# Attention probabilities: normalisation, fp16 hi/lo split and transposition path rebuilt around a DMA transpose

A Trainium2 kernel in raw Bass, reviewed for correctness before it was run.

## The reference

~~~python
import numpy as np
import jax
import jax.numpy as jnp
def _softmax(x, axis=-1):
    return jax.nn.softmax(x, axis=axis)
def _gelu(x):
    return jax.nn.gelu(x, approximate=True)
def _silu(x):
    return jax.nn.silu(x)
def _sigmoid(x):
    return jax.nn.sigmoid(x)
def _layernorm(x, axis=-1, eps=1e-05):
    m = jnp.mean(x, axis=axis, keepdims=True)
    v = jnp.var(x, axis=axis, keepdims=True)
    return (x - m) / jnp.sqrt(v + eps)
def _scatter_add(tgt, idx, src, axis=0):
    return tgt.at[idx].add(src)
def _segment_sum(src, seg, n):
    return jax.ops.segment_sum(src, seg, n)
kernel_name = 'mk_xattn_ffn_d1_seqx_r4_da533d'
def setup_inputs(seed: int=0):
    np.random.seed(seed)
    _w = jnp.asarray
    def _rec_inputs():
        import jax
        import jax.numpy as jnp
        _rk = jax.random.key(seed)
        x = -0.0003929 + 0.9999 * jax.random.normal(jax.random.fold_in(_rk, 1), (16, 256, 512), jnp.float32)
        _lenS = 256 - jax.random.randint(jax.random.fold_in(_rk, 7), (16,), 0, max(1, 256 // 4) + 1, jnp.int32)
        _lenS2 = 256 - jax.random.randint(jax.random.fold_in(_rk, 8), (16,), 0, max(1, 256 // 4) + 1, jnp.int32)
        _ctx_1024P = jax.random.normal(jax.random.fold_in(_rk, 11), (16, 16, 256), jnp.float32)
        _ctx_1024c = jax.random.dirichlet(jax.random.fold_in(_rk, 511), 0.3 * jnp.ones((16,), jnp.float32), (16, 256))
        _ctx_1024t = jnp.einsum('bsk,bkd->bsd', _ctx_1024c, _ctx_1024P)
        _ctx_1024t = _ctx_1024t * jax.lax.rsqrt(jnp.mean(jnp.square(_ctx_1024t)) + 1e-12) * 0.953939
        ctx_1024 = -0.000494167 + 1.00018 * (_ctx_1024t + 0.3 * jax.random.normal(jax.random.fold_in(_rk, 611), (16, 256, 256), jnp.float32))
        _validS = jnp.arange(256)[None, :] < _lenS[:, None]
        _validS2 = jnp.arange(256)[None, :] < _lenS2[:, None]
        _causal = jnp.tril(jnp.ones((256, 256), dtype=bool))
        mask_BxS2_bf1 = jnp.ones((16, 256), dtype=bool)
        return (x, ctx_1024, mask_BxS2_bf1)
    x, ctx_1024, mask_BxS2_bf1 = _rec_inputs()
    def _L0_xattn_setup():
        import jax, jax.numpy as jnp
        import numpy as np
        N_HEADS = 16
        N_KV_HEADS = 8
        HEAD_DIM = 128
        D_TEXT = 512
        D_VISION = 256
        GROUPS = N_HEADS // N_KV_HEADS
        key = jax.random.key(seed)
        ks = jax.random.split(key, 6)
        B, T_text, T_vis = (4, 512, 144)
        text_hidden = jax.random.normal(ks[0], (B, T_text, D_TEXT), dtype=jnp.float32)
        vision_tokens = jax.random.normal(ks[1], (B, T_vis, D_VISION), dtype=jnp.float32)
        vision_mask = jnp.ones((B, T_vis), dtype=bool)
        s = 0.02
        Wq = jax.random.normal(ks[2], (D_TEXT, N_HEADS * HEAD_DIM), dtype=jnp.float32) * s
        Wk = jax.random.normal(ks[3], (D_VISION, N_KV_HEADS * HEAD_DIM), dtype=jnp.float32) * s
        Wv = jax.random.normal(ks[4], (D_VISION, N_KV_HEADS * HEAD_DIM), dtype=jnp.float32) * s
        Wo = jax.random.normal(ks[5], (N_HEADS * HEAD_DIM, D_TEXT), dtype=jnp.float32) * s
        return {'text_hidden': text_hidden, 'vision_tokens': vision_tokens, 'vision_mask': vision_mask, 'Wq': Wq, 'Wk': Wk, 'Wv': Wv, 'Wo': Wo}
    _L0_xattn_all = _L0_xattn_setup()
    _L0_xattn_in = {k: v for k, v in _L0_xattn_all.items() if k in ('Wq', 'Wk', 'Wv', 'Wo')}
    del _L0_xattn_all
    def _L0_ffn_setup():
        import jax, jax.numpy as jnp
        import numpy as np
        E = 32
        K = 4
        G = 4
        TG = 2
        H = 512
        F = 256
        FS = 512
        SCALE = 2.0
        B, S = (2, 256)
        N = B * S
        CAP = 2 * (N * K // E)
        def _gate(x, gate_w, gate_bias):
            logits = x @ gate_w.T
            scores = jax.nn.sigmoid(logits)
            sc = scores + gate_bias
            n = x.shape[0]
            grp = sc.reshape(n, G, E // G)
            group_scores = jax.lax.top_k(grp, 2)[0].sum(-1)
            _, gidx = jax.lax.top_k(group_scores, TG)
            gmask = jnp.zeros((n, G), sc.dtype).at[jnp.arange(n)[:, None], gidx].set(1.0)
            smask = jnp.repeat(gmask, E // G, axis=1)
            tmp = jnp.where(smask > 0, sc, 0.0)
            _, topk_idx = jax.lax.top_k(tmp, K)
            topk_w = jnp.take_along_axis(scores, topk_idx, axis=1)
            topk_w = topk_w / (topk_w.sum(-1, keepdims=True) + 1e-20)
            return (topk_idx, topk_w * SCALE)
        def _moe(x, topk_idx, topk_w, w1, w2, w3):
            n = x.shape[0]
            flat_e = topk_idx.reshape(-1)
            oh = jax.nn.one_hot(flat_e, E, dtype=jnp.int32)
            pos = (jnp.cumsum(oh, axis=0) * oh).sum(-1) - 1
            keep = pos < CAP
            slot = jnp.where(keep, pos, CAP)
            x_rep = jnp.repeat(x, K, axis=0)
            buf = jnp.zeros((E, CAP, H), x.dtype).at[flat_e, slot].set(x_rep, mode='drop')
            h = jax.nn.silu(jnp.einsum('ech,ehf->ecf', buf, w1)) * jnp.einsum('ech,ehf->ecf', buf, w3)
            ob = jnp.einsum('ecf,efh->ech', h, w2)
            y = ob[flat_e, jnp.minimum(slot, CAP - 1)]
            y = jnp.where(keep[:, None], y, 0.0)
            return (y.reshape(n, K, H) * topk_w[:, :, None]).sum(1)
        key = jax.random.key(seed)
        ks = jax.random.split(key, 9)
        w = 0.02
        return {'hidden_states': jax.random.normal(ks[0], (B, S, H), jnp.float32), 'gate_w': jax.random.normal(ks[1], (E, H), jnp.float32) * w, 'gate_bias': jax.random.normal(ks[2], (E,), jnp.float32) * w, 'w1': jax.random.normal(ks[3], (E, H, F), jnp.float32) * w, 'w2': jax.random.normal(ks[4], (E, F, H), jnp.float32) * w, 'w3': jax.random.normal(ks[5], (E, H, F), jnp.float32) * w, 'shared_gate': jax.random.normal(ks[6], (H, FS), jnp.float32) * w, 'shared_up': jax.random.normal(ks[7], (H, FS), jnp.float32) * w, 'shared_down': jax.random.normal(ks[8], (FS, H), jnp.float32) * w}
    _L0_ffn_all = _L0_ffn_setup()
    _L0_ffn_in = {k: v for k, v in _L0_ffn_all.items() if k in ('gate_w', 'gate_bias', 'w1', 'w2', 'w3', 'shared_gate', 'shared_up', 'shared_down')}
    del _L0_ffn_all
    return {'x': x, 'ctx_1024': ctx_1024, 'mask_BxS2_bf1': mask_BxS2_bf1, 'L0_xattn_Wq': _L0_xattn_in['Wq'], 'L0_xattn_Wk': _L0_xattn_in['Wk'], 'L0_xattn_Wv': _L0_xattn_in['Wv'], 'L0_xattn_Wo': _L0_xattn_in['Wo'], 'L0_ffn_gate_w': _L0_ffn_in['gate_w'], 'L0_ffn_gate_bias': _L0_ffn_in['gate_bias'], 'L0_ffn_w1': _L0_ffn_in['w1'], 'L0_ffn_w2': _L0_ffn_in['w2'], 'L0_ffn_w3': _L0_ffn_in['w3'], 'L0_ffn_shared_gate': _L0_ffn_in['shared_gate'], 'L0_ffn_shared_up': _L0_ffn_in['shared_up'], 'L0_ffn_shared_down': _L0_ffn_in['shared_down']}
def reference(x, ctx_1024, mask_BxS2_bf1, L0_xattn_Wq, L0_xattn_Wk, L0_xattn_Wv, L0_xattn_Wo, L0_ffn_gate_w, L0_ffn_gate_bias, L0_ffn_w1, L0_ffn_w2, L0_ffn_w3, L0_ffn_shared_gate, L0_ffn_shared_up, L0_ffn_shared_down):
    import jax
    import jax.numpy as jnp
    def _L0_xattn_ref(text_hidden, vision_tokens, vision_mask, Wq, Wk, Wv, Wo):
        import jax, jax.numpy as jnp
        import numpy as np
        N_HEADS = 16
        N_KV_HEADS = 8
        HEAD_DIM = 128
        D_TEXT = 512
        D_VISION = 256
        GROUPS = N_HEADS // N_KV_HEADS
        B, T_text, _ = text_hidden.shape
        T_vis = vision_tokens.shape[1]
        scale = jnp.float32(np.sqrt(HEAD_DIM))
        q = (text_hidden @ Wq).reshape(B, T_text, N_HEADS, HEAD_DIM).transpose(0, 2, 1, 3)
        k = (vision_tokens @ Wk).reshape(B, T_vis, N_KV_HEADS, HEAD_DIM).transpose(0, 2, 1, 3)
        v = (vision_tokens @ Wv).reshape(B, T_vis, N_KV_HEADS, HEAD_DIM).transpose(0, 2, 1, 3)
        k = jnp.repeat(k, GROUPS, axis=1)
        v = jnp.repeat(v, GROUPS, axis=1)
        scores = jnp.einsum('bhtd,bhsd->bhts', q, k) / scale
        mask = vision_mask[:, None, None, :]
        scores = jnp.where(mask, scores, -jnp.inf)
        attn = jax.nn.softmax(scores, axis=-1)
        attn = jnp.nan_to_num(attn, nan=0.0)
        out = jnp.einsum('bhts,bhsd->bhtd', attn, v)
        out = out.transpose(0, 2, 1, 3).reshape(B, T_text, N_HEADS * HEAD_DIM)
        return out @ Wo
    def _L0_ffn_ref(hidden_states, gate_w, gate_bias, w1, w2, w3, shared_gate, shared_up, shared_down):
        import jax, jax.numpy as jnp
        import numpy as np
        E = 32
        K = 4
        G = 4
        TG = 2
        H = 512
        F = 256
        FS = 512
        SCALE = 2.0
        B, S = (2, 256)
        N = B * S
        CAP = 2 * (N * K // E)
        def _gate(x, gate_w, gate_bias):
            logits = x @ gate_w.T
            scores = jax.nn.sigmoid(logits)
            sc = scores + gate_bias
            n = x.shape[0]
            grp = sc.reshape(n, G, E // G)
            group_scores = jax.lax.top_k(grp, 2)[0].sum(-1)
            _, gidx = jax.lax.top_k(group_scores, TG)
            gmask = jnp.zeros((n, G), sc.dtype).at[jnp.arange(n)[:, None], gidx].set(1.0)
            smask = jnp.repeat(gmask, E // G, axis=1)
            tmp = jnp.where(smask > 0, sc, 0.0)
            _, topk_idx = jax.lax.top_k(tmp, K)
            topk_w = jnp.take_along_axis(scores, topk_idx, axis=1)
            topk_w = topk_w / (topk_w.sum(-1, keepdims=True) + 1e-20)
            return (topk_idx, topk_w * SCALE)
        def _moe(x, topk_idx, topk_w, w1, w2, w3):
            n = x.shape[0]
            flat_e = topk_idx.reshape(-1)
            oh = jax.nn.one_hot(flat_e, E, dtype=jnp.int32)
            pos = (jnp.cumsum(oh, axis=0) * oh).sum(-1) - 1
            keep = pos < CAP
            slot = jnp.where(keep, pos, CAP)
            x_rep = jnp.repeat(x, K, axis=0)
            buf = jnp.zeros((E, CAP, H), x.dtype).at[flat_e, slot].set(x_rep, mode='drop')
            h = jax.nn.silu(jnp.einsum('ech,ehf->ecf', buf, w1)) * jnp.einsum('ech,ehf->ecf', buf, w3)
            ob = jnp.einsum('ecf,efh->ech', h, w2)
            y = ob[flat_e, jnp.minimum(slot, CAP - 1)]
            y = jnp.where(keep[:, None], y, 0.0)
            return (y.reshape(n, K, H) * topk_w[:, :, None]).sum(1)
        b, s, h = hidden_states.shape
        x = hidden_states.reshape(-1, h)
        topk_idx, topk_w = _gate(x, gate_w, gate_bias)
        out = _moe(x, topk_idx, topk_w, w1, w2, w3)
        shared = jax.nn.silu(x @ shared_gate) * (x @ shared_up) @ shared_down
        return (out + shared).reshape(b, s, h)
    x = x + _L0_xattn_ref(_layernorm(x, axis=-1), ctx_1024, mask_BxS2_bf1, L0_xattn_Wq, L0_xattn_Wk, L0_xattn_Wv, L0_xattn_Wo)
    x = x + _L0_ffn_ref(_layernorm(x, axis=-1), L0_ffn_gate_w, L0_ffn_gate_bias, L0_ffn_w1, L0_ffn_w2, L0_ffn_w3, L0_ffn_shared_gate, L0_ffn_shared_up, L0_ffn_shared_down)
    return x
_drawn_inputs = setup_inputs
def setup_inputs(seed=0):
    import zlib
    import numpy as np
    out = dict(_drawn_inputs(seed))
    spreads = {}
    factors = {'L0_xattn_Wq': 7.164,
     'L0_xattn_Wk': 7.141,
     'L0_ffn_gate_w': 3.461,
     'L0_ffn_gate_bias': 5.787,
     'L0_ffn_w1': 3.322,
     'L0_ffn_w2': 3.253,
     'L0_ffn_w3': 3.257}
    for name, (base, spread) in spreads.items():
        noise = np.random.default_rng([zlib.crc32(name.encode()), seed]).standard_normal(out[name].shape)
        drawn = base * np.exp(spread * noise) if base else spread * noise
        out[name] = jnp.asarray(drawn.astype(out[name].dtype))
    for name, factor in factors.items():
        out[name] = (out[name] * factor).astype(out[name].dtype)
    return out
~~~

## The kernel before

This version passed the check below.

Parts that the change does not touch are left out, as marked.

~~~python
from collections import deque
from contextlib import ExitStack
import numpy as np
import concourse.bass as bass
import concourse.mybir as mybir
F32, F16, U32, U8 = mybir.dt.float32, mybir.dt.float16, mybir.dt.uint32, mybir.dt.uint8
ALU = mybir.AluOpType
ACT = mybir.ActivationFunctionType
AX = mybir.AxisListType
P = 128
B, T, D = 16, 256, 512
S, DC = 256, 256
HEADS, KV, HD = 16, 8, 128
PAIR = HEADS // KV
E, TOPK, GROUPS, TOPG = 32, 4, 4, 2
F, FS = 256, 512
ROUTE_SCALE = 2.0
CAP = 2 * (2 * 256 * TOPK // E)
N = B * T
EPG = E // GROUPS
TB, SB, KD, KC, FB, FSB = T // P, S // P, D // P, DC // P, F // P, FS // P
TURNS = B * KV
assert CAP == P
W_S = 64.0
X_S = 64.0
C_S = 16.0
V_S = 16.0
P_S = 1024.0
HS_S = 64.0
HE_S = 16.0
MASKED = 1e30
LN_EPS = 1e-5
SCORE_SCALE = 1.0 / float(np.sqrt(np.float32(HD)))
# ... lines 34 to 36 left out
class Queue:
    def __init__(self):
        self.steps, self.seen = [], {}
    def wait(self, *marks):
        for mark in marks:
            if mark is None:
                continue
            signal, value = mark
            if self.seen.get(id(signal), 0) < value:
                self.seen[id(signal)] = value
                self.steps.append(lambda eng, h=signal.handle, v=value: eng.wait_ge(h, v))
    def do(self, build, signal=None, by=1):
        if signal is None:
            self.steps.append(build)
            return None
        self.steps.append(lambda eng, h=signal.handle: build(eng).then_inc(h, by))
        signal.value += by
        return (signal, signal.value)
    def run(self, eng):
        for step in self.steps:
            step(eng)
class Split:
    def __init__(self, hi, lo):
        self.hi, self.lo = hi, lo
    def __getitem__(self, at):
        return Split(self.hi[at], self.lo[at])
def build(nc, x, ctx_t, mask, mask_cols, wq, wk, wv, wo, gate_t, gate_bias, w1, w2, w3,
          shared_gate, shared_up, shared_down, out):
    stack = ExitStack()
    with stack:
        def sbuf(name, shape, dt=F32):
            return stack.enter_context(nc.sbuf_tensor(name, [P] + list(shape), dt))
        def split(name, shape):
            both = sbuf(name, [2] + list(shape), F16)
            if len(shape) == 1:
                return Split(both[:, 0, :], both[:, 1, :])
            return Split(both[:, 0], both[:, 1])
        def signal(name):
            return Signal(stack.enter_context(nc.semaphore(name)))
        xn2_rows = nc.dram_tensor("xn2_rows", (N + CAP, D), F32, kind="Internal").ap()
        slot_table = nc.dram_tensor("slot_table", (CAP * E, 2), U32, kind="Internal").ap()
        sizes = [(KC, KV * HD), (KC, KV * HD), (KD, HEADS * HD), (HEADS, D)]
        attention_w = sbuf("attention_w", [sum(2 * k * n for k, n in sizes)], F16)
        def carve():
            at = 0
            for k, n in sizes:
                yield Split(*(attention_w[:, at + i * k * n:at + (i + 1) * k * n].rearrange("p (k n) -> p k n", k=k)
                              for i in (0, 1)))
                at += 2 * k * n
        wv_s, wk_s, wq_s, wo_s = carve()
        sg_s = split("sg_s", [KD, FS])
        su_s = split("su_s", [KD, FS])
        sd_s = split("sd_s", [FSB, D])
        gate_s = split("gate_s", [KD, E])
        CHUNK = 2048
        weight_in = [sbuf(f"weight_in{n}", [CHUNK]) for n in range(2)]
        x_in = [sbuf(f"x_in{n}", [TB, D]) for n in range(2)]
        normed = sbuf("normed", [TB, D])
        xn_t = [split(f"xn_t{n}", [KD, T]) for n in range(2)]
        ctx_in = sbuf("ctx_in", [KC, S])
        ctx_s = [split(f"ctx_s{n}", [KC, S]) for n in range(2)]
        mask_in = sbuf("mask_in", [S], U8)
        mask_add = [sbuf(f"mask_add{n}", [S]) for n in range(2)]
        mask_cols_in = sbuf("mask_cols_in", [B * SB], U8)
        value_scale = sbuf("value_scale", [B * SB])
        v_s = [split(f"v_s{n}", [SB, KV * HD]) for n in range(2)]
        q_t = split("q_t", [PAIR * T])
        k_t = split("k_t", [S])
        probs = sbuf("probs", [PAIR * TB, S])
        neg_max = sbuf("neg_max", [PAIR * TB])
        prob_sum = sbuf("prob_sum", [PAIR * TB])
        prob_inv = sbuf("prob_inv", [PAIR * TB])
        p_t = split("p_t", [SB, PAIR * T])
        o_t = split("o_t", [PAIR * T])
        stats = sbuf("stats", [TB, 6])
        mean_var = sbuf("mean_var", [TB, 2])
        var_eps = sbuf("var_eps", [TB])
        rstd = sbuf("rstd", [TB])
        minus_half = sbuf("minus_half", [TB])
        x1 = sbuf("x1", [TB, D])
        xn2 = sbuf("xn2", [TB, D])
        xn2_t = split("xn2_t", [KD, T])
        tanh_g = sbuf("tanh_g", [T])
        gated = sbuf("gated", [T])
        hidden = sbuf("hidden", [T])
        h_t = split("h_t", [FSB, T])
        bias_row = sbuf("bias_row", [E])
        exp_neg = sbuf("exp_neg", [TB, E])
        score = sbuf("score", [TB, E])
        biased = sbuf("biased", [TB, E])
        group_top = sbuf("group_top", [TB * GROUPS, 8])
        group_score = sbuf("group_score", [TB, GROUPS])
        beats = sbuf("beats", [TB, GROUPS, GROUPS])
        ties = sbuf("ties", [TB, GROUPS, GROUPS])
        lower = sbuf("lower", [GROUPS, GROUPS])
        group_rank = sbuf("group_rank", [TB, GROUPS])
        top8 = sbuf("top8", [TB, 8])
        top8_at = sbuf("top8_at", [TB, 8], U32)
        chosen = sbuf("chosen", [TB, TOPK])
        expert_no = sbuf("expert_no", [E])
# ... lines 137 to 140 left out
        weight_inv = sbuf("weight_inv", [TB])
        uses = sbuf("uses", [TB, E], F16)
        earlier = sbuf("earlier", [P], F16)
        ones = sbuf("ones", [P], F16)
        taken = sbuf("taken", [E])
        position = sbuf("position", [TB, E])
# ... lines 147 to 149 left out
        entry = [sbuf(f"entry{n}", [TB, TOPK, 2], U32) for n in range(2)]
        ident = sbuf("ident", [P])
        blank = sbuf("blank", [E, 2], U32)
        EW = KD * 2 * F + FB * D
        AHEAD = 3
        expert_in = [attention_w[:, 2 * n * EW:2 * (n + 1) * EW].bitcast(F32) for n in range(AHEAD)]
        expert_w = [Split(attention_w[:, 2 * n * EW:(2 * n + 1) * EW], attention_w[:, (2 * n + 1) * EW:(2 * n + 2) * EW])
                    for n in range(AHEAD, 2 * AHEAD)]
        rows_in = [x_in[0][:, 0, :], x_in[0][:, 1, :], x_in[1][:, 0, :]]
# ... lines 159 to 164 left out
        def bank(name):
            return stack.enter_context(nc.psum_tensor(name, [P, 512], F32))
        ps_score = [bank("ps_score0"), bank("ps_score1")]
        ps_fill = [bank("ps_fill0"), bank("ps_fill1")]
        ps_head = bank("ps_head")
        ps_query = bank("ps_query")
        ps_out = [bank("ps_out0"), bank("ps_out1")]
        bank_free = {}
        sync, pool, act, dve, pe = (Queue() for _ in range(5))
        consts = signal("consts")
        pe_query, pe_key, pe_score, pe_trans = (signal(n) for n in ("pe_query", "pe_key", "pe_score", "pe_trans"))
        pe_head, pe_out, pe_fill = signal("pe_head"), signal("pe_out"), signal("pe_fill")
        act_hi, dve_lo = signal("act_hi"), signal("dve_lo")
        pool_hi = signal("pool_hi")
        dve_max, act_exp, dve_inv, pool_norm = (signal(n) for n in ("dve_max", "act_exp", "dve_inv", "pool_norm"))
        dve_stats, pool_rstd, dve_normed = signal("dve_stats"), signal("pool_rstd"), signal("dve_normed")
        dve_residual, act_fn, dve_glu = signal("dve_residual"), signal("act_fn"), signal("dve_glu")
        dve_route, pool_entry, pool_mask = signal("dve_route"), signal("pool_entry"), signal("pool_mask")
        act_y = signal("act_y")
        in_weight = [signal(f"in_weight{n}") for n in range(2)]
        in_x = [signal(f"in_x{n}") for n in range(2)]
        in_ctx, in_mask, in_const = signal("in_ctx"), signal("in_mask"), signal("in_const")
        out_rows, out_xn2 = signal("out_rows"), signal("out_xn2")
        in_table = signal("in_table")
        scattered = [signal(f"scattered{n}") for n in range(2)]
        gathered = [signal(f"gathered{n}") for n in range(3)]
        in_expert = [signal(f"in_expert{n}") for n in range(AHEAD)]
        added = signal("added")
        out_blank = signal("out_blank")
        mark = {}
        def load(signal_, dst, src, *after):
            sync.wait(*after)
            return sync.do(lambda e: e.dma_start(dst, src), signal_, 16)
        def product(dst, a, b, first, last):
            pe.do(lambda e: e.matmul(dst, a.hi, b.hi, start=first, stop=False))
            pe.do(lambda e: e.matmul(dst, a.hi, b.lo, start=False, stop=False))
            final = lambda e: e.matmul(dst, a.lo, b.hi, start=False, stop=last)
            return final
        def products(dst, pairs, sig=None, first=True, last=True):
            for n, (a, b) in enumerate(pairs):
                final = product(dst, a, b, first and n == 0, last and n == len(pairs) - 1)
                end = n == len(pairs) - 1
                m = pe.do(final, sig if end else None)
            return m
        def split_psum(src, dst, scale, ready, vector_scale=None):
            s = scale if vector_scale is None else vector_scale
            act.wait(ready)
            hi = act.do(lambda e: e.activation(dst.hi, src, ACT.Copy, scale=s), act_hi)
            dve.wait(hi)
            return dve.do(lambda e: e.scalar_tensor_tensor(dst.lo, src, s, dst.hi, ALU.mult, ALU.subtract), dve_lo)
        def split_sbuf(src, dst, scale, ready, free=None):
            pool.wait(ready, free)
            hi = pool.do(lambda e: e.tensor_scalar(dst.hi, src, scale, 1.0, ALU.mult, ALU.mult), pool_hi)
            dve.wait(ready, free, hi)
            return dve.do(lambda e: e.scalar_tensor_tensor(dst.lo, src, scale, dst.hi, ALU.mult, ALU.subtract), dve_lo)
        side = deque()
        def begin(name, pieces):
            side.append((name, pieces))
        def piece():
            if side and next(side[0][1], "end") == "end":
# ... lines 225 to 231 left out
        def constants():
            pool.do(lambda e: e.memset(ident[:, :], 0.0), consts)
            pool.do(lambda e: e.memset(earlier[:, :], 1.0), consts)
            pool.do(lambda e: e.memset(lower[:, :, :], 1.0), consts)
# ... lines 236 to 238 left out
            pool.wait(m)
            pool.do(lambda e: e.affine_select(out=ident[:, :], in_=ident[:, :], compare_op=ALU.not_equal, fill=1.0,
                                              base=0, pattern=[[-1, P]], channel_multiplier=1), consts)
            pool.do(lambda e: e.affine_select(out=earlier[:, :], in_=earlier[:, :], compare_op=ALU.is_gt, fill=0.0,
                                              base=0, pattern=[[1, P]], channel_multiplier=-1), consts)
            pool.do(lambda e: e.affine_select(out=lower[:, :, :], in_=lower[:, :, :], compare_op=ALU.is_gt, fill=0.0,
                                              base=0, pattern=[[1, GROUPS], [-1, GROUPS]], channel_multiplier=0), consts)
            pool.do(lambda e: e.memset(ones[:, :], 1.0), consts)
# ... lines 247 to 250 left out
            mark["consts"] = m
            for q in (pool, dve, pe, act):
                q.wait(m)
            mark["mask_cols"] = load(in_const, mask_cols_in[:, :], mask_cols)
# ... lines 255 to 257 left out
            mark["value_scale"] = dve.do(lambda e: e.tensor_scalar(value_scale[:, :], mask_cols_in[:, :],
                                                                   V_S / (W_S * C_S), None, ALU.mult), dve_route)
            act.wait(mark["value_scale"])
            dve.wait(mark["value_scale"])
        def blank_rows():
# ... lines 263 to 268 left out
        def weight_job(name, dst, src, rows, cols):
            weight_jobs.append((name, dst, src, rows, cols))
        def rows_of(w):
            return w.rearrange("(k p) n -> p k n", p=P)
        def plan_weights():
            weight_job("wk", wk_s, rows_of(wk), KC, KV * HD)
            weight_job(("wq", 0), wq_s[:, :, 0:512], rows_of(wq)[:, :, 0:512], KD, 512)
            weight_job("wv", wv_s, rows_of(wv), KC, KV * HD)
            for c in range(4):
                if c:
# ... lines 279 to 313 left out
        def load_mask(b):
            mark["mask_in", b] = load(in_mask, mask_in[:, :], mask[b:b + 1, :].broadcast_to([P, S]),
                                      mark.get(("mask", b - 1)))
        def prepare_mask(b):
            pool.wait(mark["mask_in", b], mark.get(("max", (b - 1) * KV - 1)))
            mark["mask", b] = pool.do(lambda e: e.tensor_scalar(mask_add[b % 2][:, :], mask_in[:, :], -1.0, MASKED,
                                                                ALU.add, ALU.mult), pool_mask)
        def layer_norm(src, dst, ready, free):
            dve.wait(ready, mark.get("rstd"))
# ... lines 323 to 329 left out
            pool.wait(m, mark.get("normed_last"))
            m = pool.do(lambda e: e.tensor_scalar(var_eps[:, :], mean_var[:, :, 1], LN_EPS, 1.0, ALU.add, ALU.mult), pool_rstd)
            pool.wait(m)
            m = mark["rstd"] = pool.do(lambda e: e.tensor_tensor(rstd[:, :], var_eps[:, :], minus_half[:, :], ALU.pow), pool_rstd)
# ... lines 334 to 336 left out
            for t in range(TB):
                mark["normed_last"] = dve.do(lambda e, t=t: e.tensor_scalar(
                    dst[:, t, :], src[:, t, :], mean_var[:, t, 0:1], rstd[:, t:t + 1], ALU.subtract, ALU.mult), dve_normed)
        def transpose_rows(src, dst, t, ready, free, scale):
            dstb = ps_fill[1]
            pe.wait(ready, bank_free.get("fill1"))
            for k in range(KD):
                m = pe.do(lambda e, k=k: e.transpose(dstb[:, k * P:(k + 1) * P], src[:, t, k * P:(k + 1) * P], ident[:, :]),
                          pe_fill if k == KD - 1 else None)
            act.wait(*free)
            r = split_psum(dstb[:, :].rearrange("p (k t) -> p k t", k=KD), dst[:, :, t * P:(t + 1) * P], scale, m)
            bank_free["fill1"] = r
            return r
        def query(i, h):
            b, g = divmod(i, KV)
            pe.wait(mark["xn_t", b], mark["wq", g // 2], bank_free.get("query"))
            n = (g * PAIR + h) * HD
            m = products(ps_query[:, h * T:(h + 1) * T],
                         [(wq_s[:, k, n:n + HD], xn_t[b % 2][:, k, :]) for k in range(KD)],
                         pe_query if h == PAIR - 1 else None)
            if h < PAIR - 1:
                return
            act.wait(mark.get(("score_pe", i - 1)))
            mark["query_pe", i] = m
            mark["query", i] = bank_free["query"] = split_psum(ps_query[:, :], q_t, 1.0 / (W_S * X_S), m)
        def key(i):
            b, g = divmod(i, KV)
            pe.wait(mark["ctx", b], mark["wk"], bank_free.get("fill0"))
            m = products(ps_fill[0][:, 0:S], [(wk_s[:, k, g * HD:(g + 1) * HD], ctx_s[b % 2][:, k, :]) for k in range(KC)], pe_key)
            mark["key_pe", i] = m
            act.wait(mark.get(("score_pe", i - 1)))
            mark["key", i] = bank_free["fill0"] = split_psum(ps_fill[0][:, 0:S], k_t, 1.0 / (W_S * C_S), m)
        def value(b, half, s):
            cols = slice(half * 512, (half + 1) * 512)
            pe.wait(mark["ctx", b], mark["wv"], bank_free.get("fill1"))
            m = products(ps_fill[1][:, :], [(ctx_s[b % 2][:, k, s * P:(s + 1) * P], wv_s[:, k, cols]) for k in range(KC)], pe_fill)
            act.wait(mark.get(("head_pe", (b - 1) * KV - 1)))
            n = b * SB + s
            mark["value", b, half, s] = bank_free["fill1"] = split_psum(
                ps_fill[1][:, :], v_s[b % 2][:, s, cols], None, m, vector_scale=value_scale[:, n:n + 1])
        def scores(i):
            pe.wait(mark["query", i], mark["key", i], bank_free.get("score"))
            for h in range(PAIR):
                for t in range(TB):
                    c = h * T + t * P
                    m = products(ps_score[h][:, t * S:(t + 1) * S], [(q_t[:, c:c + P], k_t)],
                                 pe_score if t == TB - 1 else None)
                mark["score_pe", i, h] = m
            mark["score_pe", i] = m
        def softmax_exp(i):
            b = i // KV
            dve.wait(mark["mask", b], mark.get(("trans_pe", i - 1)))
            for c in range(PAIR * TB):
                h, t = divmod(c, TB)
                dve.wait(mark["score_pe", i, h])
                m = dve.do(lambda e, c=c, h=h, t=t: e.tensor_tensor_reduce(
                    out=probs[:, c, :], in0=ps_score[h][:, t * S:(t + 1) * S], in1=mask_add[b % 2][:, :],
                    scale=-SCORE_SCALE, scalar=3e38, op0=ALU.add, op1=ALU.min, accum_out=neg_max[:, c:c + 1]), dve_max)
                act.wait(m)
                a = act.do(lambda e, c=c: e.activation(probs[:, c, :], probs[:, c, :], ACT.Exp, bias=neg_max[:, c:c + 1],
                                                       scale=-1.0, accum_out=prob_sum[:, c:c + 1]), act_exp)
            mark["max", i] = bank_free["score"] = m
            mark["exp", i] = a
        def softmax_norm(i):
            dve.wait(mark["exp", i], mark.get(("norm", i - 1)))
            r = dve.do(lambda e: e.reciprocal(prob_inv[:, :], prob_sum[:, :]), dve_inv)
            pool.wait(r)
            for c in range(PAIR * TB):
                m = pool.do(lambda e, c=c: e.tensor_scalar(probs[:, c, :], probs[:, c, :], prob_inv[:, c:c + 1], P_S,
                                                           ALU.mult, ALU.mult), pool_norm)
            mark["norm", i] = m
        def transpose_probs(i):
            pe.wait(mark["norm", i], bank_free.get("fill0"), bank_free.get("fill1"))
            ms = []
            for s in range(SB):
                for c in range(PAIR * TB):
                    m = pe.do(lambda e, s=s, c=c: e.transpose(ps_fill[s][:, c * P:(c + 1) * P], probs[:, c, s * P:(s + 1) * P],
                                                              ident[:, :]), pe_trans if c == PAIR * TB - 1 else None)
                ms.append(m)
            mark["trans_pe", i] = ms[-1]
            act.wait(mark.get(("head_pe", i - 1)))
            for s in range(SB):
                mark["probs", i] = bank_free[f"fill{s}"] = split_psum(ps_fill[s][:, :], p_t[:, s, :], 1.0, ms[s])
        def attend(i):
            b, g = divmod(i, KV)
            pe.wait(mark["probs", i], mark["value", b, g // 4, 0], mark["value", b, g // 4, 1], bank_free.get("head"))
            m = products(ps_head[:, :], [(v_s[b % 2][:, s, g * HD:(g + 1) * HD], p_t[:, s, :]) for s in range(SB)], pe_head)
            mark["head_pe", i] = m
            act.wait(mark.get(("out_pe", i - 1)))
            mark["head", i] = bank_free["head"] = split_psum(ps_head[:, :], o_t, 1.0 / P_S, m)
        def project(i):
            b, g = divmod(i, KV)
            pe.wait(mark["head", i], mark["wo", g // 2], bank_free.get("out") if g == 0 else None)
            for t in range(TB):
                m = products(ps_out[t][:, :], [(o_t[:, h * T + t * P:h * T + (t + 1) * P], wo_s[:, g * PAIR + h, :])
                                               for h in range(PAIR)],
                             pe_out if t == TB - 1 else None, first=g == 0, last=g == KV - 1)
            mark["out_pe", i] = m
        def residual(b):
            dve.wait(mark["out_pe", b * KV + KV - 1], mark["x", b], mark.get(("rows_out", b - 1)))
            for t in range(TB):
                m = dve.do(lambda e, t=t: e.scalar_tensor_tensor(x1[:, t, :], ps_out[t][:, :], 1.0 / (V_S * W_S),
                                                                 x_in[b % 2][:, t, :], ALU.mult, ALU.add), dve_residual)
                mark["x1", b] = bank_free["out"] = m
                yield
        def gate(b):
            pe.wait(mark["xn2_t", b], mark["gate"], bank_free.get("fill1"))
            for t in range(TB):
                m = products(ps_fill[1][:, t * E:(t + 1) * E],
                             [(xn2_t[:, k, t * P:(t + 1) * P], gate_s[:, k, :]) for k in range(KD)],
                             pe_fill if t == TB - 1 else None)
            act.wait(m)
            m = act.do(lambda e: e.activation(exp_neg[:, :, :], ps_fill[1][:, 0:TB * E].rearrange("p (t e) -> p t e", e=E),
                                              ACT.Exp, scale=-1.0 / (W_S * X_S)), act_fn)
            bank_free["fill1"] = mark["exp_neg", b] = m
        def chain(build_):
            m = dve.do(build_, dve_route)
            dve.wait(m)
            return m
        def choose(b):
# ... lines 457 to 475 left out
            chain(lambda e: e.tensor_tensor(ties[:, :, :, :], ties[:, :, :, :],
                                            lower[:, :, :].unsqueeze(1).broadcast_to(full), ALU.mult))
            chain(lambda e: e.tensor_tensor(beats[:, :, :, :], beats[:, :, :, :], ties[:, :, :, :], ALU.add))
            yield
# ... lines 480 to 483 left out
            chain(lambda e: e.tensor_tensor(by_group, by_group, group_rank[:, :, :].rearrange("p t g -> p (t g)")
                                            .unsqueeze(2).broadcast_to([P, TB * GROUPS, EPG]), ALU.mult))
            for t in range(TB):
                m = dve.do(lambda e, t=t: e.max(top8[:, t, :], biased[:, t, :]), dve_route)
# ... lines 488 to 509 left out
            chain(lambda e: e.reciprocal(weight_inv[:, :], weight_sum[:, :]))
            chain(lambda e: e.tensor_scalar(weight_inv[:, :], weight_inv[:, :], ROUTE_SCALE, None, ALU.mult))
            yield
            dve.wait(mark.get(("scattered", b - 2)))
            mark["weight", b] = dve.do(lambda e: e.tensor_tensor(
                entry[b % 2][:, :, :, 1].bitcast(F32), weight[:, :, :], weight_inv[:, :].unsqueeze(2).broadcast_to([P, TB, TOPK]),
                ALU.mult), dve_route)
            yield
        def pick(table_, dst):
# ... lines 519 to 525 left out
        def rank(b):
            ps = ps_fill[1]
            pe.wait(mark["uses", b], bank_free.get("fill1"))
            for t in range(TB):
                for u in range(t + 1):
# ... lines 531 to 559 left out
        def swiglu(g_psum, u_psum, dst, scale, ready, free):
            k = 1.0 / (W_S * X_S)
            act.wait(ready, mark.get("glu_last"))
            m = act.do(lambda e: e.activation(tanh_g[:, :], g_psum, ACT.Tanh, scale=0.5 * k), act_fn)
            dve.wait(m)
# ... lines 565 to 569 left out
        def shared_up_part(b, f):
            pe.wait(mark["xn2_t", b], mark["sg"], mark["su"], bank_free.get("fill1"))
            for n, w in enumerate((sg_s, su_s)):
                m = products(ps_fill[1][:, n * T:(n + 1) * T], [(w[:, k, f * P:(f + 1) * P], xn2_t[:, k, :]) for k in range(KD)],
# ... lines 574 to 582 left out
        def shared_down_part(b, t):
            pe.wait(mark["hidden", b], mark["sd"], bank_free.get("fill1"))
            m = products(ps_fill[1][:, :], [(h_t[:, f, t * P:(t + 1) * P], sd_s[:, f, :]) for f in range(FSB)], pe_fill)
            mark["shared_pe", b] = m
# ... lines 587 to 637 left out
        def prologue():
# ... lines 639 to 655 left out
            finish("wq")
            for h in range(PAIR):
                query(0, h)
            prepare_mask(0)
            prepare_ctx(1)
        prepare_at = {0: 2, 2: 2, 4: 2, 6: 2, 7: 1, 8: 1, 9: 1}
        def attention():
            for i in range(TURNS + 1):
                b, j = divmod(i, KV)
                for _ in range(prepare_at.get(i, 0) + (i == 0)):
                    begin("weight", prepare_weight())
                    if i == 0 and "wv" not in mark:
                        finish("weight")
                if i < TURNS:
                    begin_side_work(b, j)
                    scores(i)
                    softmax_exp(i)
                if i == 0:
                    for half in range(2):
                        for s in range(SB):
                            value(0, half, s)
                if i + 1 < TURNS:
                    query(i + 1, 0)
                piece()
                if i:
                    attend(i - 1)
                if i < TURNS:
                    softmax_norm(i)
                if j in before_fillers:
                    finish(before_fillers[j])
                first, second = fillers(b, j) if i < TURNS else (lambda: None,) * 2
                first()
                if i < TURNS and b and j == 3:
                    begin("chosen", choose(b - 1))
                if i < TURNS and b and j == 6:
                    begin("slots", find_slots(b - 1))
                piece()
                if i + 1 < TURNS:
                    query(i + 1, 1)
                    piece()
                    key(i + 1)
                piece()
                second()
                piece()
                if i:
                    project(i - 1)
                piece()
                if i < TURNS and j == 7:
                    if b:
                        finish("slots")
                        record(b - 1)
                    if b + 2 < B:
                        prepare_ctx(b + 2)
                if prepare_at.get(i, 0):
                    finish("weight")
                if i < TURNS:
                    transpose_probs(i)
                if i and j == 0:
                    begin("residual", residual(b - 1))
                piece()
        def expert_views(n):
            w = expert_in[n % AHEAD]
            up = w[:, 0:KD * 2 * F].rearrange("p (k n) -> p k n", k=KD)
            down = w[:, KD * 2 * F:].rearrange("p (k n) -> p k n", k=FB)
            return up, down
        def load_expert(e_):
            up, down = expert_views(e_)
            after = [mark.get(("expert_split", e_ - AHEAD)), mark["query_pe", TURNS - 1], mark["key_pe", TURNS - 1]]
            sig = in_expert[e_ % AHEAD]
            load(sig, up[:, :, 0:F], w1[e_].rearrange("(p k) n -> p k n", p=P), *after)
            load(sig, up[:, :, F:2 * F], w3[e_].rearrange("(p k) n -> p k n", p=P))
            mark["expert_in", e_] = load(sig, down, w2[e_].rearrange("(p k) n -> p k n", p=P))
        def prepare_expert(e_, part):
            src, dst = expert_in[e_ % AHEAD], expert_w[e_ % AHEAD]
            third = EW // 3
            at = slice(part * third, (part + 1) * third)
            free = [mark.get(("expert_y_pe", e_ - AHEAD)), mark["out_pe", TURNS - 1]]
            if part < 2:
                act.wait(mark["expert_in", e_], *free)
                m = act.do(lambda e: e.activation(dst.hi[:, at], src[:, at], ACT.Copy, scale=W_S), act_hi)
            else:
                pool.wait(mark["expert_in", e_], *free)
                m = pool.do(lambda e: e.tensor_scalar(dst.hi[:, at], src[:, at], W_S, 1.0, ALU.mult, ALU.mult), pool_hi)
            dve.wait(mark["expert_in", e_], m, *free)
            mark["expert_split", e_] = dve.do(lambda e: e.scalar_tensor_tensor(
                dst.lo[:, at], src[:, at], W_S, dst.hi[:, at], ALU.mult, ALU.subtract), dve_lo)
        def load_table():
            m = load(in_table, table[:, :, :].rearrange("p e c -> p (e c)"), slot_table.rearrange("(p e) c -> p (e c)", e=E),
# ... lines 744 to 746 left out
            mark["slot_weight"] = dve.do(lambda e: e.tensor_scalar(slot_weight[:, :], table[:, :, 1].bitcast(F32),
                                                                   1.0 / (HE_S * W_S), None, ALU.mult), dve_route)
            act.wait(mark["slot_weight"])
        def gather(e_):
            pool.wait(mark.get(("rows_pe", e_ - 3)), mark["xn2_out", B - 1], mark["x1", B - 1], mark["x1", B - 2])
# ... lines 752 to 754 left out
        def expert_rows(e_):
            rows = rows_in[e_ % 3].rearrange("c (p k) -> c k p", k=KD)
            ps = ps_fill[e_ % 2]
            pe.wait(mark["gathered", e_], bank_free.get(f"fill{e_ % 2}"))
            for k in range(KD):
                m = pe.do(lambda e, k=k: e.transpose(ps[:, k * P:(k + 1) * P], rows[:, k, :], ident[:, :]),
                          pe_fill if k == KD - 1 else None)
            mark["rows_pe", e_] = m
            act.wait(mark.get(("expert_up_pe", e_ - 2)), mark["query_pe", TURNS - 1])
            mark["rows_t", e_] = bank_free[f"fill{e_ % 2}"] = split_psum(
                ps[:, :].rearrange("p (k c) -> p k c", k=KD), rows_t[e_ % 2][:, :, 0:P], X_S, m)
        def expert_up(e_):
            ps = ps_score[e_ % 2]
            w = expert_w[e_ % AHEAD][:, 0:KD * 2 * F]
            pe.wait(mark["rows_t", e_], mark["expert_split", e_], bank_free.get(f"up{e_ % 2}"), bank_free.get("score"))
            m = products(ps[:, :], [(rows_t[e_ % 2][:, k, 0:P], w[:, k * 2 * F:(k + 1) * 2 * F]) for k in range(KD)], pe_score)
            mark["expert_up_pe", e_] = m
            mark["expert_h", e_] = bank_free[f"up{e_ % 2}"] = swiglu(
                ps[:, 0:F], ps[:, F:2 * F], expert_h, HE_S, m, [mark.get(("expert_ht_pe", e_ - 1)), mark["xn_t", B - 1]])
        def expert_hidden(e_):
            cols = expert_h.rearrange("c (p f) -> c f p", f=FB)
            ps = (ps_head, ps_query)[e_ % 2]
            pe.wait(mark["expert_h", e_], bank_free.get(("head", "query")[e_ % 2]))
            for f in range(FB):
                m = pe.do(lambda e, f=f: e.transpose(ps[:, f * P:(f + 1) * P], cols[:, f, :], ident[:, :]),
                          pe_trans if f == FB - 1 else None)
            mark["expert_ht_pe", e_] = m
            act.wait(mark.get(("expert_y_pe", e_ - 2)), mark[("shared_pe", B - 1)])
            mark["expert_ht", e_] = bank_free[("head", "query")[e_ % 2]] = split_psum(
                ps[:, 0:FB * P].rearrange("p (f c) -> p f c", f=FB), expert_h_t[e_ % 2], 1.0, m)
        def expert_down(e_):
            ps = ps_out[e_ % 2]
            w = expert_w[e_ % AHEAD][:, KD * 2 * F:]
            pe.wait(mark["expert_ht", e_], bank_free.get(f"y{e_ % 2}"), bank_free.get("out"))
            m = products(ps[:, :], [(expert_h_t[e_ % 2][:, f, :], w[:, f * D:(f + 1) * D]) for f in range(FB)], pe_out)
            mark["expert_y_pe", e_] = m
            act.wait(m, mark.get(("added", e_ - 4)), mark["sd"])
            m = bank_free[f"y{e_ % 2}"] = act.do(lambda e: e.activation(
                expert_y[e_ % 4], ps[:, :], ACT.Copy, scale=slot_weight[:, e_:e_ + 1]), act_y)
            pool.wait(m, mark.get(("added", e_ - 1)), mark["rows_out", B - 1])
# ... lines 795 to 826 left out
        def experts():
# ... lines 828 to 847 left out
            pool.wait(mark["added", E - 1])
            sync.wait(mark["rows_out", B - 1], mark["xn2_out", B - 1], mark["blank"])
        prologue()
        attention()
# ... lines 852 to 859 left out
def kernel(x, ctx_1024, mask_BxS2_bf1, L0_xattn_Wq, L0_xattn_Wk, L0_xattn_Wv, L0_xattn_Wo, L0_ffn_gate_w, L0_ffn_gate_bias,
# ... lines 861 to 877 left out
    args = [nc.dram_tensor(k, a.shape, mybir.dt.from_np(a.dtype), kind="ExternalInput").ap() for k, a in arrays.items()]
    out = nc.dram_tensor("out_rows_dram", (N + CAP, D), F32, kind="ExternalOutput").ap()
# ... lines 880 to 883 left out
~~~

## The change

The change takes the transposition of the softmax probabilities off TensorE and PSUM. Pool writes the normalised fp16 high half in row layout and VectorE writes the low half. One SBUF-to-SBUF DMA transpose per turn then turns both halves into the layout that the value product reads. This removes eight PE transposes and two PSUM evacuations per turn, and it lets the transpose run under the next turn's key products.

~~~diff
--- before.py
+++ after.py
@@ -105,9 +105,12 @@
         probs = sbuf("probs", [PAIR * TB, S])
         neg_max = sbuf("neg_max", [PAIR * TB])
         prob_sum = sbuf("prob_sum", [PAIR * TB])
         prob_inv = sbuf("prob_inv", [PAIR * TB])
-        p_t = split("p_t", [SB, PAIR * T])
+        prob_scale = sbuf("prob_scale", [PAIR * TB])
+        p_rows = sbuf("p_rows", [2, PAIR * TB, S], F16)
+        p_both = sbuf("p_both", [2, PAIR * TB, SB, P], F16)
+        p_t = [Split(p_both[:, 0, :, s, :], p_both[:, 1, :, s, :]) for s in range(SB)]
         o_t = split("o_t", [PAIR * T])
         stats = sbuf("stats", [TB, 6])
         mean_var = sbuf("mean_var", [TB, 2])
         var_eps = sbuf("var_eps", [TB])
@@ -189,8 +192,9 @@
         scattered = [signal(f"scattered{n}") for n in range(2)]
         gathered = [signal(f"gathered{n}") for n in range(3)]
         in_expert = [signal(f"in_expert{n}") for n in range(AHEAD)]
         added = signal("added")
+        dve_low, turned = signal("dve_low"), signal("turned")
         out_blank = signal("out_blank")
         mark = {}
         def load(signal_, dst, src, *after):
             sync.wait(*after)
@@ -384,9 +388,9 @@
                 mark["score_pe", i, h] = m
             mark["score_pe", i] = m
         def softmax_exp(i):
             b = i // KV
-            dve.wait(mark["mask", b], mark.get(("trans_pe", i - 1)))
+            dve.wait(mark["mask", b], mark.get(("low", i - 1)), mark.get(("norm", i - 1)))
             for c in range(PAIR * TB):
                 h, t = divmod(c, TB)
                 dve.wait(mark["score_pe", i, h])
                 m = dve.do(lambda e, c=c, h=h, t=t: e.tensor_tensor_reduce(
@@ -399,29 +403,31 @@
             mark["exp", i] = a
         def softmax_norm(i):
             dve.wait(mark["exp", i], mark.get(("norm", i - 1)))
             r = dve.do(lambda e: e.reciprocal(prob_inv[:, :], prob_sum[:, :]), dve_inv)
-            pool.wait(r)
+            dve.wait(r)
+            r = dve.do(lambda e: e.tensor_scalar(prob_scale[:, :], prob_inv[:, :], P_S, None, ALU.mult), dve_inv)
+            pool.wait(r, mark.get(("probs", i - 1)))
             for c in range(PAIR * TB):
-                m = pool.do(lambda e, c=c: e.tensor_scalar(probs[:, c, :], probs[:, c, :], prob_inv[:, c:c + 1], P_S,
-                                                           ALU.mult, ALU.mult), pool_norm)
-            mark["norm", i] = m
+                mark["norm", i, c] = pool.do(lambda e, c=c: e.tensor_scalar(
+                    p_rows[:, 0, c, :], probs[:, c, :], prob_scale[:, c:c + 1], 1.0, ALU.mult, ALU.mult), pool_norm)
+            mark["norm", i] = mark["norm", i, PAIR * TB - 1]
+            dve.wait(r)
+        def softmax_low(i, cs):
+            for c in cs:
+                dve.wait(mark["norm", i, c])
+                mark["low", i] = dve.do(lambda e, c=c: e.scalar_tensor_tensor(
+                    p_rows[:, 1, c, :], probs[:, c, :], prob_scale[:, c:c + 1], p_rows[:, 0, c, :], ALU.mult, ALU.subtract),
+                    dve_low)
         def transpose_probs(i):
-            pe.wait(mark["norm", i], bank_free.get("fill0"), bank_free.get("fill1"))
-            ms = []
-            for s in range(SB):
-                for c in range(PAIR * TB):
-                    m = pe.do(lambda e, s=s, c=c: e.transpose(ps_fill[s][:, c * P:(c + 1) * P], probs[:, c, s * P:(s + 1) * P],
-                                                              ident[:, :]), pe_trans if c == PAIR * TB - 1 else None)
-                ms.append(m)
-            mark["trans_pe", i] = ms[-1]
-            act.wait(mark.get(("head_pe", i - 1)))
-            for s in range(SB):
-                mark["probs", i] = bank_free[f"fill{s}"] = split_psum(ps_fill[s][:, :], p_t[:, s, :], 1.0, ms[s])
+            sync.wait(mark["norm", i], mark["low", i], mark.get(("head_pe", i - 1)), mark.get(("probs", i - 1)))
+            mark["probs", i] = sync.do(lambda e: e.dma_start_transpose(
+                p_both[:, :, :, :, :].rearrange("p h c s t -> p (h c s) t"),
+                p_rows[:, :, :, :].rearrange("p h c s -> p (h c s)")), turned, 16)
         def attend(i):
             b, g = divmod(i, KV)
             pe.wait(mark["probs", i], mark["value", b, g // 4, 0], mark["value", b, g // 4, 1], bank_free.get("head"))
-            m = products(ps_head[:, :], [(v_s[b % 2][:, s, g * HD:(g + 1) * HD], p_t[:, s, :]) for s in range(SB)], pe_head)
+            m = products(ps_head[:, :], [(v_s[b % 2][:, s, g * HD:(g + 1) * HD], p_t[s]) for s in range(SB)], pe_head)
             mark["head_pe", i] = m
             act.wait(mark.get(("out_pe", i - 1)))
             mark["head", i] = bank_free["head"] = split_psum(ps_head[:, :], o_t, 1.0 / P_S, m)
         def project(i):
@@ -689,11 +695,17 @@
                     begin("chosen", choose(b - 1))
                 if i < TURNS and b and j == 6:
                     begin("slots", find_slots(b - 1))
                 piece()
+                if i < TURNS:
+                    softmax_low(i, range(0, PAIR * TB // 2))
                 if i + 1 < TURNS:
                     query(i + 1, 1)
                     piece()
+                if i < TURNS:
+                    softmax_low(i, range(PAIR * TB // 2, PAIR * TB))
+                    transpose_probs(i)
+                if i + 1 < TURNS:
                     key(i + 1)
                 piece()
                 second()
                 piece()
@@ -707,10 +719,8 @@
                     if b + 2 < B:
                         prepare_ctx(b + 2)
                 if prepare_at.get(i, 0):
                     finish("weight")
-                if i < TURNS:
-                    transpose_probs(i)
                 if i and j == 0:
                     begin("residual", residual(b - 1))
                 piece()
         def expert_views(n):
~~~

## The check

The check is the build for the chip, then a run in the instruction-level simulator with its race detector on. The run must end, and the outputs must be finite and agree with the reference within bounds. The ways it can end:

A. it passes
B. a data race: two accesses to the same memory (SBUF, PSUM or DRAM) that nothing orders, a PSUM bank conflict among them
C. a semaphore race: a wait that different increments can meet, or an increment or clear that is not ordered with a wait and can change what the wait sees
D. deadlock or hang: instructions wait on each other for ever, whether the build finds the cycle, the simulator stops, or the run times out
E. NaN or inf turns up in an output or on the way
F. wrong values: finite, but they differ from the reference by more than the check allows
G. a read of memory that was never written or still holds another tile's data, or an access out of bounds
H. the build refuses the kernel: no space, an operand or instruction that the hardware rules do not allow, or a check of the builder such as low-precision accumulation
I. the chip stops the program with an error

## The review, before the run

**Layout.** The DMA input is `p_rows` as [128, 2048], with column h·1024 + c·256 + s·128 + p. The output is `p_both` as [128, 16, 128], with block n = (h·4 + c)·2 + s. If block n holds the transpose of input columns n·128 to n·128+127, then `p_both[p,h,c,s,t]` equals `p_rows[t,h,c,s·128+p]`. `p_both[:, 0, :, s, :]` then gives columns (c, t) in order c·128 + t, which is the old order, so `o_t` and `project` stay correct. This block order is assumed from the call's form, because the code does not state it.

**Transpose rules.** The page "DMA: Bandwidth & Descriptors" asks for an SP or ACT queue, a 2-byte dtype, an SBUF destination, a partition count that is a multiple of 16, and 32-byte alignment. The first four hold. On alignment, `neg_max`, `prob_sum`, `prob_inv` and `prob_scale` are 16 bytes each and total 64. The tensors before them sum to 176032 bytes, a multiple of 32, so `p_rows` is aligned even without padding. All transposes come from the sync queue, and each waits for `mark.get(("probs", i - 1))`, so two are never in flight.

**`p_rows`.**
- Pool overwrites the high half after `pool.wait(r, mark.get(("probs", i - 1)))`, when the last DMA has finished reading.
- VectorE writes the low half after `mark["norm", i, c]`, so it inherits that order.
- The DMA waits for both `norm` and `low`. All four c are covered by ranges 0–1 and 2–3.

**`p_both`.** PE reads it in `attend(i-1)`. The DMA for turn i waits for `head_pe` of i−1, which is built earlier in the same trip. PE waits for `turned` through `mark["probs", i]`.

**`probs`, `prob_scale`, `prob_inv`.**
- `softmax_exp` now waits for `low` and `norm` of i−1, the only remaining readers of `probs`.
- `prob_scale` is rewritten after those same waits.
- `prob_inv` is read after `dve.wait(r)`, and the second `dve.wait(r)` covers the later reads of `prob_scale`.
- ACT rewrites `prob_sum` only after a `dve_max` that follows the reciprocal.

**Semaphores.** `turned` rises by 16 per turn to 2048, with one DMA outstanding. `dve_low` rises by 4 per turn to 512. `dve_inv` now rises by 2 per turn, and waits use the returned mark. No partial DMA count can satisfy a wait.

**Deadlock.** Every new wait names a mark built earlier. The queues are emitted in one global order, so no cycle can form. The sync queue may hold back weight loads, which costs only time.

**PSUM.** The banks `fill0` and `fill1` lose one user. `key` still waits on its own previous evacuation through `bank_free["fill0"]`. The visible `fill1` users still wait on its last evacuation. In the visible code only the replaced lines used `trans_pe` of a turn. The signal `pe_trans` is still used by `expert_hidden` and simply starts from zero there.

**Numerics.** P_S is a power of two, so folding it into `prob_scale` gives the same product. The high half stays at or below 1024, inside fp16 range. Pool and VectorE form the same fp32 product before the subtraction. No element of either buffer is read before it is written.

**Matmul shapes.** `p_t[s].hi` is [128, 4, 128] against `ps_head[:, :]` of [128, 512]. Both have 512 columns, one full bank. A builder that compared shapes rather than sizes would refuse this.

**SBUF space.** The change adds 4096 + 16 bytes per partition. The visible tensors come to about 209.6 thousand bytes after the change. "SBUF — State Buffer" gives about 208 KiB usable, which is 212992 bytes. The omitted lines probably hold two [2, 4, 32] fp32 tensors, the slot table and small items, about 2.6 thousand bytes. That leaves a few hundred bytes, so it should fit, narrowly.

**Least trusted place.** This is the `dma_start_transpose` call with its 3-D output and SBUF source. The memory margin and the 3-D moving operand come next.

Chances: A 0.75, B 0.04, C 0.01, D 0.02, E 0.01, F 0.05, G 0.01, H 0.10, I 0.01.

Forecast: A

## The result

The version passed the check.

## Why

The change moves one transposition from TensorE to a DMA, so each buffer on the path gets a new writer or reader. The pass holds because each pair is tied by a wait, and the waits can be read in the code.

**`p_rows`.** Pool writes the high half, VectorE the low half, and the sync-queue DMA reads both. The reuse is held by `pool.wait(r, mark.get(("probs", i - 1)))`: Pool starts turn i only when the DMA of turn i−1 has raised `turned` in full. VectorE waits on `mark["norm", i, c]` before each low half, so it stands behind the same DMA. In the printed order `r` already implies the same: `attend(i - 1)` is built before `softmax_norm(i)`, PE waits there for the DMA, and VectorE waits for ACT's evacuation of that product before it starts the reciprocal. The named mark is a second guard, which would be needed if the trip were reordered.

**The DMA's inputs.** It waits on `mark["norm", i], mark["low", i]`. The ranges 0–1 and 2–3 cover all four c. Had `transpose_probs(i)` been placed after the first `softmax_low` call, `mark["low", i]` would name c = 1. The low halves of c = 2 and 3 would then be unordered with the DMA, which on the first turn could read them before they were written.

**`p_both`.** There is a single buffer. The DMA waits on `mark.get(("head_pe", i - 1))`, and `attend(i - 1)` is built earlier in the same trip than `transpose_probs(i)`. PE waits on `mark["probs", i]` before it reads. In the printed order `mark["norm", i]` already implies `head_pe` of turn i−1, through the same VectorE step, so this wait too is a second guard.

**`probs` and `prob_scale`.** VectorE became a second reader of `probs`, so the old wait on `trans_pe` was replaced with `mark.get(("low", i - 1)), mark.get(("norm", i - 1))`. The `low` mark already implies `norm`, because VectorE waited for each `norm` before its low half. The same waits stand ahead of the rewrite of `prob_scale` in VectorE's queue.

**Counts.** There are 16 × 8 = 128 turns. `turned` reaches 2048 and `dve_low` 512. Each transpose waits on the one before, so no two add to `turned` together and a partial count cannot meet a wait.

**Order of queues.** Each new wait names a mark made by code that ran earlier in the build. Placing `softmax_norm(i)`, both `softmax_low` calls and `transpose_probs(i)` before `attend(i - 1)` in the trip would have left the `head_pe` mark missing, and `.get` would have dropped that wait without a word.

**PSUM.** `fill0` and `fill1` lost one user. `key` still waits on `bank_free.get("fill0")`, set by its own last evacuation. `value`, `gate` and the shared parts wait on `bank_free.get("fill1")`.

**Values.** `P_S` is 1024, a power of two, so scaling `prob_inv` by it first changes only the exponent. The block order n = (h·4 + c)·2 + s gives `p_t[s]` the columns c·128 + t that `attend` and `project` used before.

The evidence does not settle some points. The printed code does not define the block order of `dma_start_transpose`; the agreeing outputs support it. The SBUF margin cannot be counted, since some allocations are left out. Whether the change is faster is not shown, and none of the slips above was run.

## On a chip

The page "DMA: Bandwidth & Descriptors" warns that two transposing streams in flight together can silently corrupt each other. The visible DMA transposes all go through the sync queue, one at a time, but that the left-out lines add no second stream is not shown. How the chip carries out this SBUF-to-SBUF transpose of 16 blocks, and how long it takes, was not run.

## The review in hindsight

The review forecast a pass and was right. The deciding step was to take `p_rows`, `p_both`, `probs` and `prob_scale` one by one and name a wait that holds each reuse. The waits it named on Pool and on the sync queue do hold, though the order of the trip already implies both, which the review did not say. Checking that each mark is made before it is looked up also closed the deadlock, and closed the quieter risk of a `.get` that returns nothing.

Its largest doubt, 0.10 for a refused build, went to the transpose call, the SBUF margin and the 3-D moving operand. The build accepted all three. The review marked the block order as assumed, which the printed code left open, and the values then agreed. There is no real flaw to name.

## What to carry to other kernels

When a transposition moves from an engine to a DMA, list the readers and writers of the source and destination again, and find one wait for each reuse: source rewritten after the DMA has finished, destination rewritten after the last product. Where a helper looks marks up with `.get`, check that the mark is built before the lookup, because a missing one drops the wait silently. Keep one transposing stream in flight and let each DMA wait for the one before, so that a shared semaphore cannot be met by partial counts.
